# A change to a kernel

A Trainium2 kernel in Tile for eight cores. Each change is traced through the code before it is run; then its result is given, and at the end why.

## The inputs

From the reference program:

~~~python
kernel_name = 'mk_seq_postln_d1_jaxref_r4_702da6'
_drawn_inputs = setup_float32
def setup_float32(seed: int=0):
    np.random.seed(seed)
    _w = jnp.asarray
    def _L0_attn_setup():
        import jax, jax.numpy as jnp
        import numpy as np
        B, T, D = (4, 512, 256)
        def ste_sign(x):
            return jax.lax.stop_gradient(jnp.sign(x) - x) + x
        key = jax.random.key(0)
        kx, kq, kk, kv = jax.random.split(key, 4)
        return {'x': jax.random.normal(kx, (B, T, D), dtype=jnp.float32), 'bv_q': jax.random.normal(kq, (D,), dtype=jnp.float32) * 0.02, 'bv_k': jax.random.normal(kk, (D,), dtype=jnp.float32) * 0.02, 'bv_v': jax.random.normal(kv, (D,), dtype=jnp.float32) * 0.02}
    _L0_attn_in = _L0_attn_setup()
    def _L0_ffn_setup():
        import math
        import jax, jax.numpy as jnp
        import numpy as np
        CAPACITY_FACTOR = 1.25
        key = jax.random.key(0)
        ks = jax.random.split(key, 5)
        B, S, H, F, E = (4, 1024, 256, 256, 32)
        scale_in = 1.0 / math.sqrt(H)
        scale_mid = 1.0 / math.sqrt(F)
        return {'x': jax.random.normal(ks[0], (B, S, H), dtype=jnp.float32), 'w_router': jax.random.normal(ks[1], (H, E), dtype=jnp.float32) * scale_in, 'w_gate': jax.random.normal(ks[2], (E, H, F), dtype=jnp.float32) * scale_in, 'w_up': jax.random.normal(ks[3], (E, H, F), dtype=jnp.float32) * scale_in, 'w_down': jax.random.normal(ks[4], (E, F, H), dtype=jnp.float32) * scale_mid}
    _L0_ffn_in = _L0_ffn_setup()
    _d = {'L0_attn_x': _L0_attn_in['x'], 'L0_attn_bv_q': _L0_attn_in['bv_q'], 'L0_attn_bv_k': _L0_attn_in['bv_k'], 'L0_attn_bv_v': _L0_attn_in['bv_v'], 'L0_ffn_w_router': _L0_ffn_in['w_router'], 'L0_ffn_w_gate': _L0_ffn_in['w_gate'], 'L0_ffn_w_up': _L0_ffn_in['w_up'], 'L0_ffn_w_down': _L0_ffn_in['w_down']}
    _x0 = _d['L0_attn_x']
    _d['L0_attn_x'] = jax.random.normal(jax.random.fold_in(jax.random.key(0), 1), (4, 2048, 256), dtype=_x0.dtype)
    del _x0
    return _d
def setup_float32(seed=0):
    import zlib
    import numpy as np
    out = dict(_drawn_inputs(seed))
    spreads = {}
    factors = {}
    for name, (base, spread) in spreads.items():
        noise = np.random.default_rng([zlib.crc32(name.encode()), seed]).standard_normal(out[name].shape)
        drawn = base * np.exp(spread * noise) if base else spread * noise
        out[name] = jnp.asarray(drawn.astype(out[name].dtype))
    for name, factor in factors.items():
        out[name] = (out[name] * factor).astype(out[name].dtype)
    return out
def setup_inputs():
    return {k: jnp.asarray(v).astype(jnp.bfloat16) for k, v in setup_float32(0).items()}
~~~

## The kernel

This version passes the check below. Parts that the changes do not touch are left out, as marked.

~~~python
from concourse import mybir
import concourse.bass as bass
G = [list(range(8))]
BF = mybir.dt.bfloat16
F16 = mybir.dt.float16
F32 = mybir.dt.float32
I32 = mybir.dt.int32
U32 = mybir.dt.uint32
ALU = mybir.AluOpType
AF = mybir.ActivationFunctionType
ET = mybir.EngineType
AX = mybir.AxisListType
EPS = 1e-5
MAGIC = 1.5 * 2.0**23
TINY = 2.0**-126
W = 64
NX = 7
NS = 512
# ... lines 19 to 22 left out
def kernel(tc, ins, outs):
    nc = tc.nc
    out = outs[0]
    x = ins["L0_attn_x"]
    bvq, bvk, bvv = ins["L0_attn_bv_q"], ins["L0_attn_bv_k"], ins["L0_attn_bv_v"]
    wr_d = ins["L0_ffn_w_router"]
    with (
        tc.sbuf_pool(name="keep", bufs=1) as keep,
        tc.psum_pool(name="ps", bufs=1) as ps,
    ):
        def bank_y(shape, dt, name):
            return ps.tile(shape, dt, name=name, tag="y", bufs=4)
        def bank_s(shape, dt, name):
            return ps.tile(shape, dt, name=name, tag="s", bufs=3)
        def bank_m(shape, dt, name):
            return ps.tile(shape, dt, name=name, tag="m", bufs=1)
        def kt(shape, dt, name):
            return keep.tile(shape, dt, name=name)
        wts = kt([128, 3, 32, 2, 256], BF, "wts")
        hb = kt([128, 8, 256], BF, "hb")
        logit = kt([128, 8, 32], F32, "logit")
        og = kt([128, 8, 2, 32], BF, "og")
        mx = kt([128, 8, 8], F32, "mx")
        mi = kt([128, 8, 8], U32, "mi")
        pk = kt([128, 40], F32, "pk")
        gpk = kt([128, 8, 40], F32, "gpk")
        slot = kt([128, 8], F32, "slot")
        ident = kt([128, 128], BF, "ident")
        identf = kt([16, 16], F32, "identf")
        ones = kt([128, 128], BF, "ones")
        ustr = kt([128, 128], BF, "ustr")
        usib = kt([128, 128], BF, "usib")
        dif = kt([128, 128], F32, "dif")
        maskb = kt([128, 192], BF, "maskb")
        mval = kt([128, 192], F32, "mval")
        iot8 = kt([128, 8], F32, "iot8")
        iotp = kt([128, 8], F32, "iotp")
        iot8h = kt([128, 8], F32, "iot8h")
        iote = kt([128, 32], F32, "iote")
        ioteu = kt([128, 32], U32, "ioteu")
        pidc = kt([128, 1], F32, "pidc")
        pc = kt([128, 1], F32, "pc")
        bc = kt([128, 1], F32, "bc")
        wcol = kt([128, 1], F32, "wcol")
        wc2 = kt([128, 1], F32, "wc2")
        sp = kt([128, 4], F32, "sp")
        io16 = kt([128, NS], F16, "io16")
        zero32 = kt([128, 32], F32, "zero32")
        wr = kt([128, 2, 32], BF, "wr")
        cq = kt([128, 2], F32, "cq")
        bvec = kt([128, 2, 2], BF, "bvec")
        bvb = kt([128, 256], BF, "bvb")
        early_cm = tc.sbuf_pool(name="early", bufs=1)
        early = early_cm.__enter__()
        xs = early.tile([128, 16, 256], BF, name="xs")
        vv = early.tile([128, 16, 256], BF, name="vv")
        st = early.tile([128, 2, 2048], BF, name="st")
        qt = early.tile([128, 2, 1024], BF, name="qt")
        xq = early.tile([128, 8, 256], BF, name="xq")
        nc.vector.memset(ones[:], 1.0)
        nc.gpsimd.iota(dif[:], pattern=[[1, 128]], base=0, channel_multiplier=-1, allow_small_or_imprecise_dtypes=True)
        nc.vector.tensor_scalar(ident[:], dif[:], 0.0, None, op0=ALU.is_equal)
        nc.scalar.dma_start(out=bvb[:], in_=bvv[:].rearrange("(o d) -> o d", o=1).to_broadcast([128, 256]))
        nc.scalar.dma_start(out=bvec[:, 0], in_=bvq[:].rearrange("(h p) -> p h", p=128))
        nc.scalar.dma_start(out=bvec[:, 1], in_=bvk[:].rearrange("(h p) -> p h", p=128))
        for c in range(4):
            nc.sync.dma_start(
                out=xs[:, 4 * c : 4 * c + 4],
                in_=x[0, 512 * c : 512 * c + 512].rearrange("(k p) d -> p k d", p=128),
            )
        nc.scalar.dma_start(out=wr[:], in_=wr_d[:].rearrange("(h p) e -> p h e", p=128))
        pid = nc.partition_id()
        par = pid & 1
        nc.scalar.dma_start(
            out=xq[:],
            in_=x[0].rearrange("(j a two) d -> two a j d", two=2, a=128)[bass.ds(par, 1)].rearrange("o a j d -> (o a) j d"),
        )
        for e4 in range(8):
            for m, nm in enumerate(("L0_ffn_w_gate", "L0_ffn_w_up", "L0_ffn_w_down")):
                nc.sync.dma_start(
# ... lines 103 to 108 stand in the diff
        def iota(t, pattern, mult, base=0):
            nc.gpsimd.iota(t, pattern=pattern, base=base, channel_multiplier=mult, allow_small_or_imprecise_dtypes=True)
        def sign_inplace(o, i):
            nc.vector.tensor_scalar(o, i, -TINY, TINY, op0=ALU.max, op1=ALU.min)
            nc.vector.tensor_scalar(o, o, 1.0 / TINY, None, op0=ALU.mult)
        sign_inplace(bvec[:], bvec[:])
        nc.vector.tensor_tensor(cq[:], bvec[:, 0], bvec[:, 1], op=ALU.mult)
        sign_inplace(bvb[:], bvb[:])
        iota(iot8[:], [[1, 8]], 0)
        iota(iotp[:], [[0, 4], [1, 2]], 0)
        iota(mval[:], [[2, 192]], -1, base=-128)
        nc.vector.tensor_copy(pidc[:], iot8[:, bass.ds(pid, 1)])
# ... lines 121 to 149 stand in the diff
        iota(wcol[:], [[1, 1]], 1)
        iota(io16[:], [[1, NS]], 0)
        iota(sp[:], [[128, 4]], 1)
        iota(iot8h[:], [[1, 4], [0, 2]], 0)
        nc.vector.tensor_scalar(ustr[:], dif[:], 0.0, None, op0=ALU.is_gt)
        nc.vector.tensor_scalar(identf[:], dif[0:16, 0:16], 0.0, None, op0=ALU.is_equal)
# ... lines 156 to 227 stand in the diff
                nc.vector.max_index(mi[:, j], mx[:, j], logit[:, j])
            ib = ioteu[:].rearrange("p (o e) -> p o e", o=1).to_broadcast([128, 4, 32])
# ... lines 230 to 236 stand in the diff
                nc.tensor.matmul(
                    rk[:, 0:4, 0], ones[:], og[:, j : j + 1, 1].to_broadcast([128, 4, 32]), start=False, stop=False, skip_group_check=True
                )
                if jj < 3:
                    nc.tensor.matmul(
                        rk[:, jj + 1 : 4, 0], ones[:], og[:, j : j + 1, 0].to_broadcast([128, 3 - jj, 32]), start=False, stop=False,
                        skip_group_check=True,
                    )
# ... lines 245 to 270 stand in the diff
            t0, nx, ei, ee, s0, s1, vvv = (col(n) for n in ("t0", "nx", "ei", "ee", "s0", "s1", "vvv"))
# ... lines 272 to 287 stand in the diff
                nc.tensor.matmul(exp_[:], es[0:16, q : q + 1], identf[:], start=True, stop=True)
# ... lines 289 to 351 stand in the diff
            )
            _, es_ = nc.values_load_multi_w_load_instructions(
# ... lines 354 to 372 stand in the diff
            nc.vector.tensor_tensor(dl[:], logit[:], mx[:, :, 0:1].to_broadcast([128, 8, 32]), op=ALU.subtract)
            nc.scalar.activation(dl[:], dl[:], AF.Exp)
            zs = late.tile([128, 8], F32, name="zs")
            nc.vector.tensor_reduce(zs[:], dl[:], axis=AX.X, op=ALU.add)
            gate = late.tile([128, 8], F32, name="gate")
# ... lines 378 to 384 stand in the diff
                (r1,) = cc.sems
                inc = cc.remote_dma_broadcast_einops(gpk[:], pk[:], remote_sem=r1, repeat="R p f -> S p R f")
                cc.wait_inc(r1, inc, acquire=[gpk[:]])
        def capacity(gate):
            same = late.tile([128, 8], F32, name="same")
            bef = late.tile([128, 8], F32, name="bef")
            odd = late.tile([128, 8], F32, name="odd")
            nc.vector.tensor_scalar(bef[:], iot8h[:], bc[:], None, op0=ALU.is_lt)
            nc.vector.tensor_scalar(same[:], iot8h[:], bc[:], None, op0=ALU.is_equal)
            nc.vector.tensor_scalar(odd[:], iot8[:], pidc[:], None, op0=ALU.not_equal)
            nc.vector.tensor_tensor(same[:], same[:], odd[:], op=ALU.mult)
            tb = late.tile([128, 32, 8], F32, name="tb")
            cb = late.tile([128, 32], F32, name="cb")
            nc.vector.tensor_tensor(
                tb[:], gpk[:, :, 8:40].rearrange("p r e -> p e r"), bef[:].rearrange("p (o r) -> p o r", o=1).to_broadcast([128, 32, 8]), op=ALU.mult
            )
            nc.vector.tensor_reduce(cb[:], tb[:], axis=AX.X, op=ALU.add)
            ts_ = late.tile([128, 8, 8], F32, name="ts")
            sidx = late.tile([128, 8, 1], F32, name="sidx")
            nc.vector.tensor_tensor(
                ts_[:], gpk[:, :, 0:8].rearrange("p r j -> p j r"), same[:].rearrange("p (o r) -> p o r", o=1).to_broadcast([128, 8, 8]), op=ALU.mult
            )
            nc.vector.tensor_reduce(sidx[:, :, 0], ts_[:], axis=AX.X, op=ALU.add)
            ohs = late.tile([128, 8, 32], BF, name="ohs")
            nc.vector.tensor_tensor(
                ohs[:], iote[:].rearrange("p (o e) -> p o e", o=1).to_broadcast([128, 8, 32]), sidx[:].to_broadcast([128, 8, 32]), op=ALU.is_equal
            )
            r2 = bank_m([128, 8, 32], F32, "r2")
            nc.tensor.matmul(r2[:], ustr[:], og[:, :, 0], start=True, stop=False, skip_group_check=True)
            nc.tensor.matmul(r2[:], usib[:], ohs[:], start=False, stop=False, skip_group_check=True)
            for j in range(7):
                for q, o_ in enumerate((og[:, j : j + 1, 0], ohs[:, j : j + 1])):
                    nc.tensor.matmul(
                        r2[:, j + 1 :], ones[:], o_.to_broadcast([128, 7 - j, 32]), start=False, stop=(j == 6 and q == 1),
                        skip_group_check=True,
                    )
            pr8 = late.tile([128, 8, 32], F32, name="pr8")
            nc.vector.tensor_tensor(
                pr8[:], r2[:], cb[:].rearrange("p (o e) -> p o e", o=1).to_broadcast([128, 8, 32]), op=ALU.add
            )
            nc.vector.tensor_tensor(pr8[:], pr8[:], og[:, :, 0], op=ALU.mult)
# ... lines 426 to 440 stand in the diff
                z = late.tile([128, 2, 256], F32, name="z", bufs=2)
                for jj in range(2):
                    t = 2 * pr + jj
                    j = base + t
                    zp = bank_y([128, 256], F32, "zp")
                    for k in range(4):
# ... lines 447 to 453 stand in the diff
        def send(pc_, fin):
            ag = late.tile([128, 8, 2, 256], BF, name=f"ag{pc_}")
            with tc.collective(replica_groups=G, shared_outs=[ag[:]], sems=1) as cc:
                (r2_,) = cc.sems
                inc = cc.remote_dma_broadcast_einops(ag[:], fin[:], remote_sem=r2_, repeat="R p n f -> S p R n f")
                cc.wait_inc(r2_, inc, acquire=[ag[:]])
            for r in range(8):
                nc.sync.dma_start(
# ... lines 462 to 485 stand in the diff
~~~

## The check

Each version is built for the chip and then run in the instruction-level simulator with its race detector on. The run must end, and the outputs must be finite and agree with the reference within bounds. A version can fail by a data race, a semaphore race, a deadlock, NaN or inf, wrong values, a read of memory that it has not written, or a refusal by the build. The simulator fills memory that was never written with NaN and refuses most reads of bytes that still belong to an earlier tile. Tile gives a tile its slot at its first write; tiles of one tag take their slots in the order in which the code first writes them, while other ready work may be reordered; a deadlock over slots is found when the kernel is built.

## Change 1, to the kernel above

~~~diff
--- before.py
+++ after.py
@@ -103,6 +103,8 @@
                     out=wts[:, m, 4 * e4 : 4 * e4 + 4],
                     in_=ins[nm][4 * e4 : 4 * e4 + 4].rearrange("e (c p) f -> p e c f", p=128),
                 )
+        man = tc.manual_schedule(engines={ET.PE, ET.Activation, ET.DVE})
+        man.__enter__()
         wu = bank_m([128, 128], F32, "wu")
         for _ in range(36):
             nc.tensor.matmul(wu[:], ones[:], ones[:], start=True, stop=True)
@@ -121,29 +123,38 @@
         nc.vector.tensor_copy(pc[:], iotp[:, bass.ds(pid, 1)])
         nc.vector.tensor_scalar(mval[:], mval[:], pc[:], 0.0, op0=ALU.add, op1=ALU.is_lt)
         nc.vector.tensor_scalar(maskb[:], mval[:], -30000.0, None, op0=ALU.mult)
-        def prep(c):
-            ks = slice(4 * c, 4 * c + 4)
-            sg = early.tile([128, 4, 256], BF, name="sg", bufs=2)
-            sign_inplace(sg[:], xs[:, ks])
-            tp = bank_s([128, 2, 4, 128], BF, "tp")
+        sgs, tps = {}, {}
+        def prep_sign(c):
+            sgs[c] = early.tile([128, 4, 256], BF, name="sg", bufs=2)
+            sign_inplace(sgs[c][:], xs[:, 4 * c : 4 * c + 4])
+        def prep_tr(c):
+            tps[c] = tp = bank_s([128, 2, 4, 128], BF, "tp")
             for k in range(4):
                 for h in range(2):
-                    nc.tensor.transpose(tp[:, h, k], sg[:, k, 128 * h : 128 * h + 128], ident[:])
+                    nc.tensor.transpose(tp[:, h, k], sgs[c][:, k, 128 * h : 128 * h + 128], ident[:])
             nc.scalar.copy(
                 st[:, :, 512 * c : 512 * c + 512], tp[:].rearrange("p h k t -> p h (k t)")
             )
+        def prep_q(c):
             for h in range(2):
                 nc.vector.tensor_scalar(
                     qt[:, h, 256 * c : 256 * c + 256],
-                    st[:, h, 512 * c : 512 * c + 512].rearrange("p (i two) -> p two i", two=2)[:, bass.ds(par, 1)].rearrange("p o i -> p (o i)"),
+                    tps[c][:, h].rearrange("p k (i two) -> p two k i", two=2)[:, bass.ds(par, 1)].rearrange("p o k i -> p (o k) i"),
                     cq[:, h : h + 1],
                     None,
                     op0=ALU.mult,
                 )
+        def prep_v(c):
             for k in range(4):
                 nc.gpsimd.tensor_tensor(vv[:, 4 * c + k], xs[:, 4 * c + k], bvb[:], op=ALU.mult)
-        for c in range(4):
-            prep(c)
+        prep_sign(0)
+        prep_tr(0)
+        prep_sign(1)
+        prep_tr(1)
+        prep_v(0)
+        prep_v(1)
+        prep_q(0)
+        prep_q(1)
         nc.vector.memset(zero32[:], 0.0)
         iota(iote[:], [[1, 32]], 0)
         iota(ioteu[:], [[1, 32]], 0)
@@ -156,72 +167,103 @@
         nc.vector.tensor_scalar(bc[:], pidc[:], pc[:], 0.5, op0=ALU.subtract, op1=ALU.mult)
         nc.vector.tensor_scalar(usib[:], dif[:], pc[:], 0.0, op0=ALU.add, op1=ALU.is_gt)
         nc.vector.tensor_scalar(wc2[:], wcol[:], -float(W), -float(W + NS), op0=ALU.mult, op1=ALU.add)
-        def rstd(mv, n, eps, name):
+        def rstd(mv, n, eps, name, eng=nc.gpsimd):
             v = keep.tile([128, n], F32, name=name + "v", bufs=2)
             t = keep.tile([128, n], F32, name=name + "t", bufs=2)
             y = keep.tile([128, n], F32, name=name + "y", bufs=2)
             nb = keep.tile([128, n], F32, name=name + "b", bufs=2)
-            nc.vector.tensor_scalar(v[:], mv[:, :, 1], eps, None, op0=ALU.add)
-            nc.vector.tensor_scalar(y[:].bitcast(I32), v[:].bitcast(I32), -0.5, 1597463007.0, op0=ALU.mult, op1=ALU.add)
+            eng.tensor_scalar(v[:], mv[:, :, 1], eps, None, op0=ALU.add)
+            eng.tensor_scalar(y[:].bitcast(I32), v[:].bitcast(I32), -0.5, 1597463007.0, op0=ALU.mult, op1=ALU.add)
+            if eng is nc.gpsimd:
+                eng.tensor_scalar(v[:], v[:], -0.5, None, op0=ALU.mult)
             for _ in range(3):
-                nc.vector.tensor_tensor(t[:], y[:], y[:], op=ALU.mult)
-                nc.vector.scalar_tensor_tensor(t[:], t[:], -0.5, v[:], op0=ALU.mult, op1=ALU.mult)
-                nc.vector.scalar_tensor_tensor(y[:], t[:], 1.5, y[:], op0=ALU.add, op1=ALU.mult)
-            nc.vector.scalar_tensor_tensor(nb[:], mv[:, :, 0], -1.0, y[:], op0=ALU.mult, op1=ALU.mult)
+                eng.tensor_tensor(t[:], y[:], y[:], op=ALU.mult)
+                if eng is nc.gpsimd:
+                    eng.tensor_tensor(t[:], t[:], v[:], op=ALU.mult)
+                    eng.tensor_scalar(t[:], t[:], 1.5, None, op0=ALU.add)
+                    eng.tensor_tensor(y[:], t[:], y[:], op=ALU.mult)
+                else:
+                    eng.scalar_tensor_tensor(t[:], t[:], -0.5, v[:], op0=ALU.mult, op1=ALU.mult)
+                    eng.scalar_tensor_tensor(y[:], t[:], 1.5, y[:], op0=ALU.add, op1=ALU.mult)
+            if eng is nc.gpsimd:
+                eng.tensor_tensor(nb[:], mv[:, :, 0], y[:], op=ALU.mult)
+                eng.tensor_scalar(nb[:], nb[:], -1.0, None, op0=ALU.mult)
+            else:
+                eng.scalar_tensor_tensor(nb[:], mv[:, :, 0], -1.0, y[:], op0=ALU.mult, op1=ALU.mult)
             return y, nb
         def stats(src, mv):
             stt = keep.tile([128, 6], F32, name="bst", bufs=4)
             nc.vector.bn_stats(stt[:], src)
             nc.vector.bn_aggr(mv, stt[:])
-        def attention(g):
-            yt = [bank_y([128, 2, 256], F32, "yacc") for _ in range(2)]
-            mv = keep.tile([128, 4, 2], F32, name="mv1", bufs=2)
+        yts = {}
+        mvs = {}
+        ats = {}
+        def qk(g, kb):
             base = 4 * g
-            for kb in range(8 * g + 8):
-                j0 = max(kb // 2, base)
-                diag = kb // 2 >= base
-                at = early.tile([128, 512], BF, name="at", bufs=4)
-                n = 128 * (base + 4 - j0)
-                q0 = 128 * j0
-                sc = bank_s([128, 512], F32, "sc")
-                for h in range(2):
-                    nc.tensor.matmul(
-                        sc[:, 0:n], st[:, h, 128 * kb : 128 * kb + 128], qt[:, h, q0 : q0 + n],
-                        start=h == 0, stop=(h == 1 and not diag),
-                    )
-                if diag:
-                    m0 = 64 if kb % 2 == 0 else 0
-                    nc.tensor.matmul(sc[:, 0:128], ident[:], maskb[:, m0 : m0 + 128], start=False, stop=True)
-                nc.scalar.activation(at[:, 0:n], sc[:, 0:n], AF.Sigmoid, scale=0.25)
-                for j in range(j0, base + 4):
-                    y = yt[(j - base) // 2]
-                    nc.tensor.matmul(
-                        y[:, j % 2], at[:, 128 * (j - j0) : 128 * (j - j0) + 128], vv[:, kb],
-                        start=kb == 0 and j % 2 == 0, stop=False, skip_group_check=True,
-                    )
-                    if kb == 2 * j + 1:
-                        nc.tensor.matmul(y[:, j % 2], ident[:], xq[:, j], start=False, stop=True, skip_group_check=True)
-                        stats(y[:, j % 2], mv[:, j - base])
-            return yt, mv
-        def route(g, yt, mv):
+            j0 = max(kb // 2, base)
+            diag = kb // 2 >= base
+            at = early.tile([128, 512], BF, name="at", bufs=4)
+            n = 128 * (base + 4 - j0)
+            q0 = 128 * j0
+            sc = bank_s([128, 512], F32, "sc")
+            for h in range(2):
+                nc.tensor.matmul(
+                    sc[:, 0:n], st[:, h, 128 * kb : 128 * kb + 128], qt[:, h, q0 : q0 + n],
+                    start=h == 0, stop=(h == 1 and not diag),
+                )
+            if diag:
+                m0 = 64 if kb % 2 == 0 else 0
+                nc.tensor.matmul(sc[:, 0:128], ident[:], maskb[:, m0 : m0 + 128], start=False, stop=True)
+            nc.scalar.activation(at[:, 0:n], sc[:, 0:n], AF.Sigmoid, scale=0.25)
+            ats[g, kb] = at
+        def av(g, kb):
+            base = 4 * g
+            j0 = max(kb // 2, base)
+            if kb == 0:
+                yts[g] = [bank_y([128, 2, 256], F32, "yacc") for _ in range(2)]
+                mvs[g] = keep.tile([128, 4, 2], F32, name="mv1", bufs=2)
+            yt, at = yts[g], ats[g, kb]
+            for j in range(j0, base + 4):
+                y = yt[(j - base) // 2]
+                nc.tensor.matmul(
+                    y[:, j % 2], at[:, 128 * (j - j0) : 128 * (j - j0) + 128], vv[:, kb],
+                    start=kb == 0 and j % 2 == 0, stop=False, skip_group_check=True,
+                )
+                if kb == 2 * j + 1:
+                    nc.tensor.matmul(y[:, j % 2], ident[:], xq[:, j], start=False, stop=True, skip_group_check=True)
+            if kb % 4 == 3 and kb // 2 > base:
+                for jj in range(2):
+                    stats(yt[(kb // 2 - base) // 2][:, jj], mvs[g][:, kb // 2 - base - 1 + jj])
+        nos, ois, exs, xts, pts, yTs = {}, {}, {}, {}, {}, {}
+        def route(g):
             base = 4 * g
             js = slice(base, base + 4)
-            rs, nb = rstd(mv, 4, EPS, "r1")
+            rs, nb = rstd(mvs[g], 4, EPS, "r1")
+            yield
+            yield
+            yield
+            yield
             for jj in range(4):
                 j = base + jj
-                nc.scalar.activation(hb[:, j], yt[jj // 2][:, jj % 2], AF.Identity, scale=rs[:, jj : jj + 1], bias=nb[:, jj : jj + 1])
+                if jj % 2 == 0:
+                    nc.scalar.activation(hb[:, j], yts[g][jj // 2][:, jj % 2], AF.Identity, scale=rs[:, jj : jj + 1], bias=nb[:, jj : jj + 1])
+                else:
+                    nc.vector.tensor_scalar(hb[:, j], yts[g][jj // 2][:, jj % 2], rs[:, jj : jj + 1], nb[:, jj : jj + 1], op0=ALU.mult, op1=ALU.add)
+            yield
+            tpb = bank_m([128, 4, 2, 128], BF, "tpb")
+            for jj in range(4):
+                for h in range(2):
+                    nc.tensor.transpose(tpb[:, jj, h], hb[:, base + jj, 128 * h : 128 * h + 128], ident[:])
+            ht = keep.tile([128, 4, 2, 128], BF, name="ht", bufs=1)
+            nc.vector.tensor_copy(ht[:, 0:2], tpb[:, 0:2])
+            nc.scalar.copy(ht[:, 2:4], tpb[:, 2:4])
+            yield
             lg = bank_m([128, 4, 32], F32, "lg")
-            for pr in range(2):
-                tpb = bank_s([128, 2, 2, 128], BF, "tpb")
-                for jj in range(2):
-                    for h in range(2):
-                        nc.tensor.transpose(tpb[:, jj, h], hb[:, base + 2 * pr + jj, 128 * h : 128 * h + 128], ident[:])
-                ht = keep.tile([128, 2, 2, 128], BF, name="ht", bufs=2)
-                nc.vector.tensor_copy(ht[:], tpb[:])
-                for jj in range(2):
-                    for h in range(2):
-                        nc.tensor.matmul(lg[:, 2 * pr + jj], ht[:, jj, h], wr[:, h], start=h == 0, stop=h == 1)
+            for jj in range(4):
+                for h in range(2):
+                    nc.tensor.matmul(lg[:, jj], ht[:, jj, h], wr[:, h], start=h == 0, stop=h == 1)
             nc.vector.tensor_copy(logit[:, js], lg[:])
+            yield
             for j in range(base, base + 4):
                 nc.vector.max(mx[:, j], logit[:, j])
             for j in range(base, base + 4):
@@ -230,7 +272,9 @@
             mb = mi[:, js, 0:1].to_broadcast([128, 4, 32])
             nc.vector.tensor_tensor(og[:, js, 0], ib, mb, op=ALU.is_equal)
             nc.vector.tensor_tensor(og[:, js, 1], ib, mb, op=ALU.is_gt)
-            rk = bank_s([128, 5, 2, 32], F32, "rk")
+            yield
+            yield
+            rk = bank_m([128, 5, 2, 32], F32, "rk")
             for jj in range(4):
                 j = base + jj
                 nc.tensor.matmul(rk[:, 4], ones[:], og[:, j], start=jj == 0, stop=jj == 3, skip_group_check=True)
@@ -245,26 +289,30 @@
             nc.tensor.matmul(rk[:, 0:4, 0], ustr[:], og[:, js, 0], start=False, stop=True, skip_group_check=True)
             prod = keep.tile([128, 4, 32], F32, name="prod", bufs=2)
             nc.vector.tensor_tensor(prod[:], rk[:, 0:4, 0], og[:, js, 0], op=ALU.mult)
+            nos[g] = no = keep.tile([128, 2, 32], F32, name=f"no{g}")
+            nc.vector.tensor_copy(no[:], rk[:, 4])
             nc.vector.tensor_reduce(slot[:, js], prod[:], axis=AX.X, op=ALU.add)
-            no = keep.tile([128, 2, 32], F32, name=f"no{g}")
-            nc.vector.tensor_copy(no[:], rk[:, 4])
-            oi = keep.tile([1, 32], I32, name=f"oi{g}")
+            ois[g] = oi = keep.tile([1, 32], I32, name=f"oi{g}")
             nc.vector.tensor_copy(oi[:], no[0:1, 1])
-            return no, oi
-        def dispatch(g):
-            base = 4 * g
+            yield
             xt = keep.tile([128, 2, NS + W], BF, name=f"xt{g}")
             nc.gpsimd.memset(xt[:, :, NS:], 0.0)
+            pjs = []
+            for jj in range(4):
+                pj = keep.tile([128, NS], BF, name="pj", bufs=4)
+                nc.vector.tensor_scalar(pj[:], io16[:], slot[:, base + jj : base + jj + 1], None, op0=ALU.is_equal)
+                pjs.append(pj)
+            yield
             xp = [bank_y([128, 512], F32, "xp") for _ in range(2)]
             for jj in range(4):
-                pj = keep.tile([128, NS], BF, name="pj", bufs=2)
-                nc.vector.tensor_scalar(pj[:], io16[:], slot[:, base + jj : base + jj + 1], None, op0=ALU.is_equal)
                 for h in range(2):
-                    nc.tensor.matmul(xp[h][:], hb[:, base + jj, 128 * h : 128 * h + 128], pj[:], start=jj == 0, stop=jj == 3)
+                    nc.tensor.matmul(xp[h][:], hb[:, base + jj, 128 * h : 128 * h + 128], pjs[jj][:], start=jj == 0, stop=jj == 3)
             nc.vector.tensor_copy(xt[:, 0, 0:NS], xp[0][:])
             nc.scalar.copy(xt[:, 1, 0:NS], xp[1][:])
-            return xt
-        def extras(g, no):
+            xts[g] = xt
+            yield
+        def extras(g):
+            no = nos[g]
             def col(name):
                 return keep.tile([128, 32], F32, name=name, bufs=2)
             cnt, off = no[:, 0], no[:, 1]
@@ -272,16 +320,23 @@
             es = keep.tile([128, 2], F32, name="es", bufs=2)
             nc.vector.tensor_scalar(t0[:], cnt, 1.0 / W, -(W + 1.0) / (2.0 * W), op0=ALU.mult, op1=ALU.add)
             nc.vector.tensor_scalar(t0[:], t0[:], MAGIC, None, op0=ALU.add)
+            yield
             nc.vector.tensor_scalar(nx[:], t0[:], MAGIC, 0.0, op0=ALU.subtract, op1=ALU.max)
             nc.vector.tensor_tensor_scan(ei[:], nx[:], zero32[:], 0.0, op0=ALU.add, op1=ALU.add)
+            yield
             nc.vector.tensor_tensor(ee[:], ei[:], nx[:], op=ALU.subtract)
             nc.vector.tensor_scalar(s0[:], ee[:], wcol[:], None, op0=ALU.is_le)
+            yield
             nc.vector.scalar_tensor_tensor(s1[:], ei[:], wcol[:], s0[:], op0=ALU.is_gt, op1=ALU.mult)
             nc.vector.scalar_tensor_tensor(t0[:], s1[:], 1.0, iote[:], op0=ALU.mult, op1=ALU.mult, accum_out=es[:, 0:1])
+            yield
             nc.vector.tensor_tensor(vvv[:], cnt, off, op=ALU.add)
             nc.vector.scalar_tensor_tensor(vvv[:], ee[:], float(W), vvv[:], op0=ALU.mult, op1=ALU.add)
+            yield
             nc.vector.scalar_tensor_tensor(t0[:], vvv[:], wc2[:], s1[:], op0=ALU.add, op1=ALU.mult, accum_out=es[:, 1:2])
             nc.vector.tensor_scalar(es[:, 1:2], es[:, 1:2], float(NS), None, op0=ALU.add)
+            yield
+            yield
             exi = []
             for q in range(2):
                 exp_ = bank_m([1, 16], F32, "exp")
@@ -289,63 +344,71 @@
                 ex = keep.tile([1, 16], I32, name=f"ex{q}{g}")
                 nc.vector.tensor_copy(ex[:], exp_[:])
                 exi.append(ex)
-            return exi
+            exs[g] = exi
         def unsort_prep(g):
             base = 4 * g
             js = slice(base, base + 4)
             hl = keep.tile([128, 2, 4], BF, name="hl", bufs=2)
             nc.vector.tensor_copy(hl[:, 0], slot[:, js])
             nc.vector.tensor_tensor(hl[:, 1], slot[:, js], hl[:, 0], op=ALU.subtract)
-            srow = keep.tile([128, NS], F16, name="srow", bufs=2)
-            sr = bank_s([128, 4, 128], F32, "sr")
+            yield
+            srow = keep.tile([128, NS], F16, name="srow", bufs=1)
+            sr = bank_m([128, 4, 128], F32, "sr")
             for k in range(4):
                 for q in range(2):
                     nc.tensor.matmul(
                         sr[:, k], hl[:, q, k : k + 1].to_broadcast([128, 128]), ident[:], start=q == 0, stop=q == 1
                     )
             nc.vector.tensor_copy(srow[:], sr[:].rearrange("p a b -> p (a b)"))
-            pt = keep.tile([128, 4, NS], BF, name=f"pt{g}")
+            pts[g] = pt = keep.tile([128, 4, NS], BF, name=f"pt{g}")
             for k in range(4):
+                yield
                 nc.vector.tensor_scalar(pt[:, k], srow[:], sp[:, k : k + 1], None, op0=ALU.is_equal)
-            return pt
         why = "window starts are prefix sums of token counts, at most 512; experts are at most 31"
-        def window_group(xt, yT, starts, weight_of):
-            n = len(starts)
-            for q in range((n + 1) // 2):
-                m = min(2, n - 2 * q)
-                gp = bank_s([128, 2, 4, W], F32, "gp")
-                for s in range(m):
-                    w = weight_of(2 * q + s)
-                    o = starts[2 * q + s]
+        def gate_up(xt, pair):
+            m = len(pair)
+            gp = bank_s([128, 2, 4, W], F32, "gp")
+            for s, (w, o) in enumerate(pair):
+                for k in range(2):
                     for f in range(4):
-                        for k in range(2):
-                            nc.tensor.matmul(
-                                gp[:, s, f], w[:, f // 2, k, (f % 2) * 128 : (f % 2) * 128 + 128],
-                                xt[:, k, bass.ds(o, W)], start=k == 0, stop=k == 1,
-                            )
-                sl = late.tile([128, 2, 2, W], BF, name="sl", bufs=3)
-                hm = late.tile([128, 2, 2, W], BF, name="hm", bufs=3)
-                nc.scalar.activation(sl[:, 0:m], gp[:, 0:m, 0:2], AF.Silu)
-                nc.vector.tensor_tensor(hm[:, 0:m], sl[:, 0:m], gp[:, 0:m, 2:4], op=ALU.mult)
-                yp = bank_y([128, 2, 2, W], F32, "yp")
-                for s in range(m):
-                    w = weight_of(2 * q + s)
-                    for hh in range(2):
-                        for k in range(2):
-                            nc.tensor.matmul(
-                                yp[:, s, hh], w[:, 2, k, 128 * hh : 128 * hh + 128], hm[:, s, k],
-                                start=k == 0, stop=k == 1,
-                            )
-                for s in range(m):
-                    nc.scalar.copy(yT[:, :, bass.ds(starts[2 * q + s], W)], yp[:, s])
-        def ffn(g, xt, oi, exi):
-            yT = keep.tile([128, 2, NS + W], BF, name=f"yT{g}")
+                        nc.tensor.matmul(
+                            gp[:, s, f], w[:, f // 2, k, (f % 2) * 128 : (f % 2) * 128 + 128],
+                            xt[:, k, bass.ds(o, W)], start=k == 0 and f == 0 and s == 0, stop=k == 1 and f == 3 and s == m - 1,
+                            skip_group_check=True,
+                        )
+            sl = keep.tile([128, 2, 2, W], BF, name="sl", bufs=3)
+            hm = keep.tile([128, 2, 2, W], BF, name="hm", bufs=3)
+            nc.scalar.activation(sl[:, 0:m], gp[:, 0:m, 0:2], AF.Silu)
+            nc.vector.tensor_tensor(hm[:, 0:m], sl[:, 0:m], gp[:, 0:m, 2:4], op=ALU.mult)
+            return hm
+        def down(yT, pair, hm):
+            yp = bank_y([128, 2, 2, W], F32, "yp")
+            for s, (w, o) in enumerate(pair):
+                for hh in range(2):
+                    for k in range(2):
+                        nc.tensor.matmul(
+                            yp[:, s, hh], w[:, 2, k, 128 * hh : 128 * hh + 128], hm[:, s, k],
+                            start=k == 0, stop=k == 1,
+                        )
+            for s, (w, o) in enumerate(pair):
+                nc.scalar.copy(yT[:, :, bass.ds(o, W)], yp[:, s])
+        def ffn(g):
+            xt, oi, exi = xts[g], ois[g], exs[g]
+            yTs[g] = yT = keep.tile([128, 2, NS + W], BF, name=f"yT{g}")
+            pend = []
+            def step(pair):
+                pend.append((pair, gate_up(xt, pair)))
+                if len(pend) > 2:
+                    p, hm = pend.pop(0)
+                    down(yT, p, hm)
             for grp in range(4):
                 _, os_ = nc.values_load_multi_w_load_instructions(
                     oi[0:1, 8 * grp : 8 * grp + 8], engines=[ET.PE, ET.Activation], min_val=0, max_val=NS,
                     skip_runtime_bounds_check_because=why,
                 )
-                window_group(xt, yT, os_, lambda i, grp=grp: wts[:, :, 8 * grp + i])
+                for q in range(4):
+                    step([(wts[:, :, 8 * grp + 2 * q + i], os_[2 * q + i]) for i in range(2)])
+                    yield
             _, os_ = nc.values_load_multi_w_load_instructions(
                 exi[1][0:1, 0:NX], engines=[ET.PE, ET.Activation], min_val=0, max_val=NS,
                 skip_runtime_bounds_check_because=why,
@@ -354,19 +417,22 @@
                 exi[0][0:1, 0:NX], engines=[ET.DVE, ET.Pool], min_val=0, max_val=31,
                 skip_runtime_bounds_check_because=why,
             )
-            wx = []
-            for i in range(NX):
-                t = late.tile([128, 3, 2, 256], BF, name="wx", bufs=4)
-                wx.append(t)
-            done = set()
-            def wof(i):
-                if i not in done:
-                    done.add(i)
-                    eng = nc.vector if i % 2 == 0 else nc.gpsimd
-                    eng.tensor_copy(wx[i][:], wts[:, :, bass.ds(es_[i], 1)].rearrange("p m o k f -> p (m o) k f"))
-                return wx[i]
-            window_group(xt, yT, os_, wof)
-            return yT
+            ws = []
+            def fetch(i):
+                t = keep.tile([128, 3, 2, 256], BF, name="wx", bufs=4)
+                eng = nc.vector if i % 2 == 0 else nc.gpsimd
+                eng.tensor_copy(t[:], wts[:, :, bass.ds(es_[i], 1)].rearrange("p m o k f -> p (m o) k f"))
+                ws.append(t)
+            for i in range(4):
+                fetch(i)
+            for q in range((NX + 1) // 2):
+                step([(ws[i], os_[i]) for i in range(2 * q, min(NX, 2 * q + 2))])
+                for i in range(2 * q + 4, min(NX, 2 * q + 6)):
+                    fetch(i)
+                yield
+            for p, hm in pend:
+                down(yT, p, hm)
+            yield
         ga = kt([128, 8], F32, "ga")
         def gates():
             dl = late.tile([128, 8, 32], F32, name="dl")
@@ -378,7 +444,7 @@
             nc.vector.reciprocal(gate[:], zs[:])
             nc.vector.tensor_scalar(gate[:], gate[:], 0.5, None, op0=ALU.mult)
             return gate
-        def exchange(nos):
+        def exchange():
             nc.vector.tensor_tensor(pk[:, 8:40], nos[0][:, 0], nos[1][:, 0], op=ALU.add)
             nc.vector.tensor_copy(pk[:, 0:8], mi[:, :, 0])
             with tc.collective(replica_groups=G, shared_outs=[gpk[:]], sems=1) as cc:
@@ -426,15 +492,18 @@
             pos = late.tile([128, 8], F32, name="pos")
             nc.vector.tensor_reduce(pos[:], pr8[:], axis=AX.X, op=ALU.add)
             nc.vector.scalar_tensor_tensor(ga[:], pos[:], CAP, gate[:], op0=ALU.is_lt, op1=ALU.mult)
-        def finish(g, yT, pt):
+        def finish(g):
+            yT, pt = yTs[g], pts[g]
             base = 4 * g
             ys = late.tile([128, 4, 256], BF, name="ys", bufs=2)
-            tq = bank_s([128, 4, 2, 128], BF, "tq")
+            tq = bank_m([128, 4, 2, 128], BF, "tq")
             for k in range(4):
                 for h in range(2):
                     nc.tensor.transpose(tq[:, k, h], yT[:, h, 128 * k : 128 * k + 128], ident[:])
             nc.vector.tensor_copy(ys[:, 0:2], tq[:, 0:2].rearrange("p k h t -> p k (h t)"))
             nc.scalar.copy(ys[:, 2:4], tq[:, 2:4].rearrange("p k h t -> p k (h t)"))
+            yield
+            prs = []
             for pr in range(2):
                 fin = keep.tile([128, 2, 256], BF, name=f"fin{g}{pr}")
                 mv = late.tile([128, 2, 2], F32, name="mv2", bufs=2)
@@ -447,7 +516,11 @@
                         nc.tensor.matmul(zp[:], pt[:, k, 128 * t : 128 * t + 128], ys[:, k], start=k == 0, stop=k == 3)
                     nc.vector.scalar_tensor_tensor(z[:, jj], zp[:], ga[:, j : j + 1], hb[:, j], op0=ALU.mult, op1=ALU.add)
                     stats(z[:, jj], mv[:, jj])
+                    yield
                 rs, nb = rstd(mv, 2, EPS / 4, "r2")
+                prs.append((fin, z, rs, nb))
+            for pr, (fin, z, rs, nb) in enumerate(prs):
+                yield
                 for jj in range(2):
                     nc.scalar.activation(fin[:, jj], z[:, jj], AF.Identity, scale=rs[:, jj : jj + 1], bias=nb[:, jj : jj + 1])
                 send(2 * g + pr, fin)
@@ -462,24 +535,55 @@
                     out=out[r // 2, 512 * pc_ : 512 * pc_ + 512].rearrange("(j a two) d -> two a j d", two=2, a=128)[r % 2],
                     in_=ag[:, r],
                 )
-        yt0, mv0 = attention(0)
-        no0, oi0 = route(0, yt0, mv0)
-        yt1, mv1 = attention(1)
-        no1, oi1 = route(1, yt1, mv1)
+        def chain(*gens):
+            for gen in gens:
+                yield from gen
+        def call(f, *a):
+            f(*a)
+            yield
+        items = [(0, kb) for kb in range(8)] + [(1, kb) for kb in range(16)]
+        later = {1: (prep_sign, 2), 2: (prep_tr, 2), 3: (prep_sign, 3), 4: (prep_tr, 3)}
+        side = None
+        for n in range(len(items) + 2):
+            if n < len(items):
+                qk(*items[n])
+            if n >= 2:
+                av(*items[n - 2])
+                if items[n - 2] == (0, 7):
+                    side = chain(route(0), extras(0))
+            if n in later:
+                f, c = later[n]
+                f(c)
+                if f is prep_tr:
+                    prep_v(c)
+                    prep_q(c)
+            if side is not None and n > 10:
+                next(side, None)
         early_cm.__exit__(None, None, None)
         late_cm = tc.sbuf_pool(name="late", bufs=1)
         late = late_cm.__enter__()
-        xt0 = dispatch(0)
-        ex0 = extras(0, no0)
-        exchange((no0, no1))
-        gate = gates()
-        pt0 = unsort_prep(0)
-        yT0 = ffn(0, xt0, oi0, ex0)
-        capacity(gate)
-        xt1 = dispatch(1)
-        ex1 = extras(1, no1)
-        pt1 = unsort_prep(1)
-        finish(0, yT0, pt0)
-        yT1 = ffn(1, xt1, oi1, ex1)
-        finish(1, yT1, pt1)
+        for _ in side:
+            pass
+        def gates_capacity():
+            exchange()
+            yield
+            gate = gates()
+            yield
+            yield
+            yield
+            capacity(gate)
+            yield
+        side = chain(route(1), extras(1), gates_capacity(), unsort_prep(0), unsort_prep(1))
+        for _ in ffn(0):
+            next(side, None)
+        for _ in side:
+            pass
+        side = finish(0)
+        for _ in ffn(1):
+            next(side, None)
+        for _ in side:
+            pass
+        for _ in finish(1):
+            pass
+        man.__exit__(None, None, None)
         late_cm.__exit__(None, None, None)
~~~

### Trace

1. The diff, hunk by hunk.
 - `man = tc.manual_schedule(engines={ET.PE, ET.Activation, ET.DVE})` opens before the warm-up matmuls and closes at the end.
 - `prep` splits into `prep_sign`, `prep_tr`, `prep_q` and `prep_v`. `prep_q` now reads PSUM tile `tps[c]` (tag `s`).
 - `rstd` gains a Pool branch, now the default.
 - `attention` becomes `qk` and `av` (tags `s`, `y`, `at`).
 - `route` becomes a generator with `dispatch` folded in. `tpb` and `rk` move to tag `m`; `ht` has one buffer, `pj` four.
 - `extras` and `unsort_prep` become generators; `sr` moves to tag `m`.
 - `window_group` becomes `gate_up` and `down`, with list `pend` between them. `sl`, `hm` and `wx` move to `keep`; `wx` keeps `bufs=4`.
 - `finish` becomes a generator with `tq` on tag `m`. The driver interleaves all of these.

2. `prep_q`: `tps[c][:, h]` is [128, 4, 128], then [128, 2, 4, 64], then [128, 1, 4, 64], then [128, 4, 64]. The output is [128, 256]. Element k·64+i takes column 2i+par of block k, the same value as the old read of `st`. Is a bf16 PSUM read at an odd element legal? The Trainium skill's PSUM page allows reads at any multiple of the element size, so the access is legal. Whether the builder accepts 4×64 against 256 is not shown. The counts agree at 256, so this stays a small residual risk.

3. Tag `s` at start: `tp`(0) and `tp`(1) take two of three slots. `prep_q(0)` and `prep_q(1)` read both on DVE before any `sc` is issued. In the loop, `prep_tr(2)` at n=2 is followed by `prep_q(2)` in the same trip. In code order the reads of each `tp` on DVE come before the next `sc`.

4. Does `av` run before `vv` exists? At n=10 `av(1, 0)` uses `vv[:, 0]`. `vv[:, 8..15]` come from `prep_v(2)` at n=2 and `prep_v(3)` at n=4, and are first read at kb=8 of g=1, which is n=18. `st` for kb=8 is read at n=16. `qt` columns 512 and up are read from n=8, written at n=2 and n=4. Every read follows its writer.

5. Tag `y`, four slots: `yts[0]` at n=2, `yts[1]` at n=10. `side` starts stepping at n=11. `route(0)` reads `yts[0]` into `hb` on its fifth step (n=15). `xp` asks for two slots on the twelfth (n=22), after those reads, so two slots are free.
 For g=1, `route(1)` frees `yts[1]` on the fifth `ffn(0)` trip, while `yp` meanwhile uses the other two slots. `hb` needs only `rs` and `nb` from Pool and the finished `yts[1]`. It closes.

6. Tag `m`, one slot: `tpb`, `lg`, `rk`, `exp`, `sr`, `r2` and `tq` come from one `chain`, which is sequential. Each is copied out on DVE or ACT before the next is written, and `for _ in side: pass` drains before `finish(0)` starts. No overlap.

7. Pool `rstd`: `v` becomes -0.5v only after `y` has its seed. Then t = y², t·v, +1.5, y·t, the same Newton step as before. `nb` = -(mean·y). Values match, and operands are all SBUF, as Pool requires.

8. `gate_up` accumulation: one bank, `start` only at k=0, f=0, s=0. That clears the bank's bits, so other columns' first matmuls overwrite and their k=1 matmuls add. These are disjoint columns, the idiom that the skill's PSUM page permits.

9. `pend` during the regular windows: after steps 1 and 2 its length is 1 and 2. Step 3 makes 3 and pops one. After 16 steps it holds pairs 15 and 16. `hm` has three buffers; step 4's `hm` needs pair 1's slot, and `down` of pair 1 was issued in step 3. It fits.

10. The extra windows, `NX = 7`, `wx` with `bufs=4`. `for i in range(4): fetch(i)` fills all four slots with `ws[0]` to `ws[3]`. Trips:
 - q=0: `gate_up` on ws0 and ws1; `pend` = [15, 16, q0]; `down(15)`. Then `range(4, 6)`: `fetch(4)` on DVE and `fetch(5)` on Pool.
 - q=1: `gate_up` on ws2 and ws3; `pend` = [16, q0, q1]; `down(16)`. Then `fetch(6)`.
 - q=2: `gate_up` on ws4 and ws5 is issued first; then `pend` = [q0, q1, q2] and `down(q0)`.

11. Which slot does `fetch(4)` get, and when is it free? It reuses that of ws0. The last reader of ws0 is not `gate_up` but `down`: `w[:, 2, k, 128 * hh : 128 * hh + 128]`. For q0 that is issued in trip q=2, after `gate_up(q2)`.
 - DVE: `fetch(4)` waits for `down(q0)` on PE.
 - PE: `gate_up(q2)` reads `ws[4]`, so waits for `fetch(4)`, and stands ahead of `down(q0)` in code order.
 The old `window_group` issued both halves of a pair before the next, so this wait was always met.

12. Can anything break the cycle? PE could take `down(q0)` ahead of `gate_up(q2)` if free to reorder, but the new manual schedule names ET.PE, whose evident purpose is to hold code order. DVE is held as well: the `hm` multiply for q1 stands behind `fetch(4)`. `fetch(5)` on Pool waits for ws1, also read last by `down(q0)`. There is no fifth slot, and no earlier `down`: `if len(pend) > 2` never pops q0 sooner. The cycle fetch(4) → down(q0) → gate_up(q2) → fetch(4) is certain and independent of timing.

13. Remaining places: `z`, `mv2` and the `r2` tags in `finish` keep two live entries with two buffers. `keep` plus the larger of `early` and `late` comes to about 205,500 B of about 212,800, so space holds on the printed tiles.

14. Weighing: the certain fault is the `wx` slot cycle in `ffn(0)`'s extra windows. Such a slot deadlock is found while the kernel is being built, before any values exist. The shape question of step 2 is the only rival and is weak. The forecast is a deadlock.

Verdict before the run: it deadlocks (chance of passing: 5 in 100).

### Result

The version deadlocked.

~~~text
concourse.bass_interp.DeadlockException: Deadlock detected!
Tile wx_1452 (needed by I-1453, InstTensorCopy from kernel.py::424) is waiting for a slot of tag 'wx' (without tag= or offset=, a tile's tag is its name) of pool 'keep' (bufs=4); all of that tag's slots are held by wx_1412, wx_1414, wx_1416, wx_1418.
If the tiles on a line above must be live at the same time, raise bufs= for their tag or give some of them another tag.
Core 0, ins I-1455, InstTensorCopy from kernel.py::424 deadlocked waiting for instruction I-1453, InstTensorCopy from kernel.py::424 to start in instruction I-1455
Core 0, ins I-1456, InstTensorTensor from kernel.py::333 deadlocked waiting for instruction I-1453, InstTensorCopy from kernel.py::424 to start in instruction I-1456
Core 0, ins I-1457, InstTensorScalarPtr from kernel.py::334 deadlocked waiting for instruction I-1456, InstTensorTensor from kernel.py::333 to complete in instruction I-1457
Core 0, ins I-1478, InstTensorTensor from kernel.py::382 deadlocked waiting for instruction I-1457, InstTensorScalarPtr from kernel.py::334 to start in instruction I-1478
Core 0, ins I-1491, InstTensorCopy from kernel.py::424 deadlocked waiting for instruction I-1478, InstTensorTensor from kernel.py::382 to start in instruction I-1491
Core 0, ins I-1491, InstTensorCopy from kernel.py::424 deadlocked waiting for instruction I-1455, InstTensorCopy from kernel.py::424 to start in instruction I-1491
Core 0, ins I-1492, InstTensorScalarPtr from kernel.py::336 deadlocked waiting for instruction I-1457, InstTensorScalarPtr from kernel.py::334 to complete in instruction I-1492
Core 0, ins I-1492, InstTensorScalarPtr from kernel.py::336 deadlocked waiting for instruction I-1491, InstTensorCopy from kernel.py::424 to start in instruction I-1492
Core 0, ins I-1493, InstTensorScalarPtr from kernel.py::337 deadlocked waiting for instruction I-1492, InstTensorScalarPtr from kernel.py::336 to complete in instruction I-1493
[cut]
~~~

## Trying a fix

Steps 10 to 12 found it: I-1453 is `fetch(4)` in `ffn(0)`, wanting wx_1452 while wx_1412 to wx_1418, `ws[0]` to `ws[3]`, hold all four slots. A repair must issue `down(q0)` before `fetch(4)`; popping earlier does so without more SBUF.

~~~diff
--- before.py
+++ after.py
@@ -428,6 +428,8 @@
             for q in range((NX + 1) // 2):
                 step([(ws[i], os_[i]) for i in range(2 * q, min(NX, 2 * q + 2))])
-                for i in range(2 * q + 4, min(NX, 2 * q + 6)):
-                    fetch(i)
+                if q > 0:
+                    down(yT, *pend.pop(0))
+                    for i in range(2 * q + 2, min(NX, 2 * q + 4)):
+                        fetch(i)
                 yield
             for p, hm in pend:
~~~

Trip 1 now issues `down(q0)` before `fetch(4)` and `fetch(5)`, trip 2 issues `down(q1)` before `fetch(6)`, and trip 3 issues `down(q2)`, leaving only q3 for the tail. Every `wx` slot wait then points to earlier code, and each fetch precedes its `gate_up`. Window order in `yT` and the space total stay the same. The remaining risk is a fault later in the build or in the values that the deadlock hid. Chance of passing: 76 in 100.

The patched version passed the check.

The run confirms that issuing `down(q0)` before `fetch(4)` removes the cycle; the patched version was not run on a chip. The patch cures the fault and keeps four slots, but the extra windows' lag falls from two pairs to one, and fetches 4 to 6 come a trip later. The sentence "A repair must issue `down(q0)` before `fetch(4)`" is too strong, since issuing `down(q0)` ahead of `gate_up(q2)`, even after `fetch(4)`, would also break this cycle, and so would a slot for each of the seven weights. Those three more slots of 3,072 B would not fit, however: they take the total of 205,536 B to 214,752 B, above the about 212,800 B available.

## Why change 1 failed

A slot is kept until its tile's last use, here a read, and under a fixed order on an engine that read must stand ahead of whatever on the same engine needs the refilled slot. The first half is Tile's slot rule. The second comes from `manual_schedule`: the message shows written order held on DVE, and the same call names PE, whose side the message does not print. Before the change, `window_group` issued a pair's last reads before the next pair's first, so four slots were enough.

On a chip. The build stops while the instructions are being ordered, so no program exists and nothing reaches a chip.

The trace in hindsight. The forecast was right. Steps 10 to 12 decided it, and their trip counts recompute: fetches 4 and 5 after q=0, 6 after q=1, `down(q0)` in q=2. Step 6 is false where it says the tag `m` tiles "come from one `chain`": `tpb` and `rk` come from two chains, and `tq` comes from `finish`, which is in none. Its conclusion still holds, as each is drained first. Step 13's total of about 205,500 agrees with a recount of 205,536. Step 12's purpose for `manual_schedule` was a guess, which the message's "to start in" lines support for DVE. Step 2's doubt about shape is settled: the patched version keeps `prep_q` and passes.

To carry over. When a change delays the consumer of a pooled tile through a pending list under a fixed issue order, find the tile's last reader and check that it is issued before the first instruction that needs the refilled slot.
